# Feed-forward tail: residual loads, output stores and hidden scaling of the last two pipeline steps redistributed between buffers and engines

A Trainium2 kernel in raw Bass, reviewed for correctness before it was run.

## The reference

~~~python
import numpy as np
import jax
import jax.numpy as jnp
def _softmax(x, axis=-1):
    return jax.nn.softmax(x, axis=axis)
def _gelu(x):
    return jax.nn.gelu(x, approximate=True)
def _silu(x):
    return jax.nn.silu(x)
def _sigmoid(x):
    return jax.nn.sigmoid(x)
def _layernorm(x, axis=-1, eps=1e-05):
    m = jnp.mean(x, axis=axis, keepdims=True)
    v = jnp.var(x, axis=axis, keepdims=True)
    return (x - m) / jnp.sqrt(v + eps)
def _scatter_add(tgt, idx, src, axis=0):
    return tgt.at[idx].add(src)
def _segment_sum(src, seg, n):
    return jax.ops.segment_sum(src, seg, n)
kernel_name = 'mk_flamingo_gated_d1_seqx_r4_ea8c8d'
def setup_inputs(seed: int=0):
    np.random.seed(seed)
    _w = jnp.asarray
    def _rec_inputs():
        import jax
        import jax.numpy as jnp
        _rk = jax.random.key(seed)
        x = -0.000125 + 0.9999 * jax.random.normal(jax.random.fold_in(_rk, 1), (8, 256, 1024), jnp.float32)
        _lenS = 256 - jax.random.randint(jax.random.fold_in(_rk, 7), (8,), 0, max(1, 256 // 4) + 1, jnp.int32)
        _lenS2 = 256 - jax.random.randint(jax.random.fold_in(_rk, 8), (8,), 0, max(1, 256 // 4) + 1, jnp.int32)
        _ctx_4096P = jax.random.normal(jax.random.fold_in(_rk, 11), (8, 16, 1024), jnp.float32)
        _ctx_4096c = jax.random.dirichlet(jax.random.fold_in(_rk, 511), 0.3 * jnp.ones((16,), jnp.float32), (8, 256))
        _ctx_4096t = jnp.einsum('bsk,bkd->bsd', _ctx_4096c, _ctx_4096P)
        _ctx_4096t = _ctx_4096t * jax.lax.rsqrt(jnp.mean(jnp.square(_ctx_4096t)) + 1e-12) * 0.953939
        ctx_4096 = -1.52775e-05 + 0.999936 * (_ctx_4096t + 0.3 * jax.random.normal(jax.random.fold_in(_rk, 611), (8, 256, 1024), jnp.float32))
        _g = jax.random.normal(jax.random.fold_in(_rk, 9001), (2, 1), jnp.float32)
        _g = jnp.sign(_g) * jnp.maximum(jnp.abs(_g), 1.0) + (_g == 0) * 1.0
        g_xattn = _g[0]
        g_ffn = _g[1]
        return (x, ctx_4096, g_xattn, g_ffn)
    x, ctx_4096, g_xattn, g_ffn = _rec_inputs()
    def _L0_xattn_setup():
        import jax, jax.numpy as jnp
        import numpy as np
        H = 8
        C = 2
        def _autocorrelation(Q, K, V):
            B, L, D = Q.shape
            d = D // H
            q = Q.reshape(B, L, H, d).transpose(0, 2, 1, 3)
            k = K.reshape(B, L, H, d).transpose(0, 2, 1, 3)
            v = V.reshape(B, L, H, d).transpose(0, 2, 1, 3)
            qf = jnp.fft.fft(q, axis=2)
            kf = jnp.fft.fft(k, axis=2)
            corr = jnp.fft.ifft(qf * jnp.conj(kf), axis=2).real
            topk = int(C * np.log(L))
            w, idx = jax.lax.top_k(corr.transpose(0, 1, 3, 2), topk)
            w = jax.nn.softmax(w, axis=-1)
            pos = jnp.arange(L)[:, None]
            out = jnp.zeros_like(v)
            for i in range(topk):
                g = jnp.minimum(idx[:, :, None, :, i] + pos, L - 1)
                out = out + w[:, :, None, :, i] * jnp.take_along_axis(v, g, axis=2)
            return out.transpose(0, 2, 1, 3).reshape(B, L, D)
        key = jax.random.key(seed)
        k1, k2, k3 = jax.random.split(key, 3)
        B, L, D = (16, 128, 1024)
        Q = jax.random.normal(k1, (B, L, D), dtype=jnp.float32)
        K = jax.random.normal(k2, (B, L, D), dtype=jnp.float32)
        V = jax.random.normal(k3, (B, L, D), dtype=jnp.float32)
        return {'Q': Q, 'K': K, 'V': V}
    _L0_xattn_all = _L0_xattn_setup()
    _L0_xattn_in = {k: v for k, v in _L0_xattn_all.items() if k in ()}
    del _L0_xattn_all
    def _L0_ffn_setup():
        import jax, jax.numpy as jnp
        import numpy as np
        EPS = 1e-06
        QMAX = 127.0
        def _quant_act(x):
            s = jnp.max(jnp.abs(x), axis=-1, keepdims=True) / QMAX
            s = jnp.maximum(s, 1e-08)
            q = jnp.clip(jnp.round(x / s), -QMAX, QMAX)
            return (q, s)
        def _quant_w(W):
            ws = jnp.max(jnp.abs(W), axis=1, keepdims=True) / QMAX
            ws = jnp.maximum(ws, 1e-08)
            Wq = jnp.clip(jnp.round(W / ws), -QMAX, QMAX)
            return (Wq, ws)
        key = jax.random.key(seed)
        k1, k2, k3, k4, k5 = jax.random.split(key, 5)
        B, S, D, I = (4, 512, 1024, 2752)
        return {'hidden_states': jax.random.normal(k1, (B, S, D), dtype=jnp.float32), 'rmsnorm_weight': jax.random.uniform(k2, (D,), dtype=jnp.float32), 'Wg': jax.random.normal(k3, (I, D), dtype=jnp.float32) * 0.02, 'Wu': jax.random.normal(k4, (I, D), dtype=jnp.float32) * 0.02, 'Wd': jax.random.normal(k5, (D, I), dtype=jnp.float32) * 0.02}
    _L0_ffn_all = _L0_ffn_setup()
    _L0_ffn_in = {k: v for k, v in _L0_ffn_all.items() if k in ('rmsnorm_weight', 'Wg', 'Wu', 'Wd')}
    del _L0_ffn_all
    return {'x': x, 'ctx_4096': ctx_4096, 'g_xattn': g_xattn, 'g_ffn': g_ffn, 'L0_ffn_rmsnorm_weight': _L0_ffn_in['rmsnorm_weight'], 'L0_ffn_Wg': _L0_ffn_in['Wg'], 'L0_ffn_Wu': _L0_ffn_in['Wu'], 'L0_ffn_Wd': _L0_ffn_in['Wd']}
def reference(x, ctx_4096, g_xattn, g_ffn, L0_ffn_rmsnorm_weight, L0_ffn_Wg, L0_ffn_Wu, L0_ffn_Wd):
    import jax
    import jax.numpy as jnp
    def _L0_xattn_ref(Q, K, V):
        import jax, jax.numpy as jnp
        import numpy as np
        H = 8
        C = 2
        def _autocorrelation(Q, K, V):
            B, L, D = Q.shape
            d = D // H
            q = Q.reshape(B, L, H, d).transpose(0, 2, 1, 3)
            k = K.reshape(B, L, H, d).transpose(0, 2, 1, 3)
            v = V.reshape(B, L, H, d).transpose(0, 2, 1, 3)
            qf = jnp.fft.fft(q, axis=2)
            kf = jnp.fft.fft(k, axis=2)
            corr = jnp.fft.ifft(qf * jnp.conj(kf), axis=2).real
            topk = int(C * np.log(L))
            w, idx = jax.lax.top_k(corr.transpose(0, 1, 3, 2), topk)
            w = jax.nn.softmax(w, axis=-1)
            pos = jnp.arange(L)[:, None]
            out = jnp.zeros_like(v)
            for i in range(topk):
                g = jnp.minimum(idx[:, :, None, :, i] + pos, L - 1)
                out = out + w[:, :, None, :, i] * jnp.take_along_axis(v, g, axis=2)
            return out.transpose(0, 2, 1, 3).reshape(B, L, D)
        return _autocorrelation(Q, K, V)
    def _L0_ffn_ref(hidden_states, rmsnorm_weight, Wg, Wu, Wd):
        import jax, jax.numpy as jnp
        import numpy as np
        EPS = 1e-06
        QMAX = 127.0
        def _quant_act(x):
            s = jnp.max(jnp.abs(x), axis=-1, keepdims=True) / QMAX
            s = jnp.maximum(s, 1e-08)
            q = jnp.clip(jnp.round(x / s), -QMAX, QMAX)
            return (q, s)
        def _quant_w(W):
            ws = jnp.max(jnp.abs(W), axis=1, keepdims=True) / QMAX
            ws = jnp.maximum(ws, 1e-08)
            Wq = jnp.clip(jnp.round(W / ws), -QMAX, QMAX)
            return (Wq, ws)
        B, S, D = hidden_states.shape
        x = hidden_states.reshape(B * S, D)
        x = x * jax.lax.rsqrt(jnp.mean(x * x, axis=-1, keepdims=True) + EPS)
        x = x * rmsnorm_weight
        q, s = _quant_act(x)
        Wgq, wsg = _quant_w(Wg)
        Wuq, wsu = _quant_w(Wu)
        gate = jnp.einsum('td,id->ti', q, Wgq) * s * wsg.T
        up = jnp.einsum('td,id->ti', q, Wuq) * s * wsu.T
        h = jax.nn.silu(gate) * up
        q2, s2 = _quant_act(h)
        Wdq, wsd = _quant_w(Wd)
        out = jnp.einsum('ti,di->td', q2, Wdq) * s2 * wsd.T
        return out.reshape(B, S, D)
    x = x + jnp.tanh(g_xattn[0]) * _L0_xattn_ref(_layernorm(x, axis=-1), ctx_4096, ctx_4096)
    x = x + jnp.tanh(g_ffn[0]) * _L0_ffn_ref(_layernorm(x, axis=-1), L0_ffn_rmsnorm_weight, L0_ffn_Wg, L0_ffn_Wu, L0_ffn_Wd)
    return x
_drawn_inputs = setup_inputs
def setup_inputs(seed=0):
    import zlib
    import numpy as np
    out = dict(_drawn_inputs(seed))
    spreads = {}
    factors = {}
    for name, (base, spread) in spreads.items():
        noise = np.random.default_rng([zlib.crc32(name.encode()), seed]).standard_normal(out[name].shape)
        drawn = base * np.exp(spread * noise) if base else spread * noise
        out[name] = jnp.asarray(drawn.astype(out[name].dtype))
    for name, factor in factors.items():
        out[name] = (out[name] * factor).astype(out[name].dtype)
    return out
~~~

## The kernel before

This version passed the check below.

Parts that the change does not touch are left out, as marked.

~~~python
import math
from contextlib import ExitStack
import concourse.bass as bass
from concourse import mybir
from concourse.alu_op_type import AluOpType as ALU
F32 = mybir.dt.float32
BF16 = mybir.dt.bfloat16
ACT = mybir.ActivationFunctionType
AX_X = mybir.AxisListType.X
P = 128
HALF = 512
HEADS = HALF // P
MAGIC = 1.5 * 2.0 ** 23
QMAX = 127.0
TAKEN = -3.0e38
LN_EPS = 1e-5
RMS_EPS = 1e-6
STEP_USES = 22
BACK_USES = 12
RING = 4
C_FWD = 0
C_FWDU = 4 * P
C_INV = 8 * P
C_AGG = C_INV + 4 * P
C_SUM = C_AGG + 4 * P
C_IDENT = C_SUM + P
C_END = C_IDENT + P
def dft_constants():
    import numpy as np
    L = 2 * P
# ... lines 31 to 71 left out
def attention_and_weights(nc, sems, io, scratch):
    B, L, D = io["x"].shape
    I = io["wg"].shape[0]
    UNITS = 2 * B
    TOPK = int(2 * math.log(L))
    PER, ROWS = row_tiles(I, B)
    NK = D // P
    NI = -(-I // P)
    WD_HALF = NI // 2
    WD_GROUPS = [(0, 4), (4, 8), (8, 11)]
    assert L == 2 * P and D == 2 * HALF and len(ROWS) == 3 and NI == 22 and 8 < TOPK < 16
    ctx = ExitStack()
    with ctx:
        def sb(name, shape, dt=F32):
            return ctx.enter_context(nc.sbuf_tensor(name, shape, dt))
        def sem(name):
            return sems.enter_context(nc.semaphore(name))
# ... lines 89 to 102 left out
        QS = sb("QS", [P, 2, HALF])
        KS = [sb(f"KS{h}", [P, 2, 2, HALF]) for h in range(2)]
        US = [sb(f"US{h}", [P, 2, 2, HALF]) for h in range(2)]
        PT = sb("PT", [P, 2, 2, HALF])
        CR = sb("CR", [P, HEADS, L])
# ... lines 108 to 110 left out
        ODD = sb("ODD", [P, HEADS, P])
        Z = sb("Z", [P, HEADS])
        rz = sb("rz", [P, HEADS])
        R = sb("R", [P, HEADS, L])
        W = sb("W", [P, HEADS, L])
        WT = sb("WT", [P, 2, HALF])
        WS = sb("WS", [P, 2, 2, HALF])
# ... lines 118 to 132 left out
        bank = [ctx.enter_context(nc.psum_tensor(f"bank{i}", [P, 512], F32)) for i in range(RING)]
        corr = [ctx.enter_context(nc.psum_tensor(f"corr{i}", [P, HEADS, P], F32)) for i in range(2)]
        agg = [ctx.enter_context(nc.psum_tensor(f"agg{i}", [P, HALF], F32)) for i in range(2)]
# ... lines 136 to 195 left out
        class Step:
            def __init__(self, s, h, batch, front=True, back=True):
# ... lines 198 to 200 left out
                first_wt = 6 if front else 0
                self.at = {"fwd": 0, "wt": first_wt, "wfwd": first_wt + 2, "fwdu": 12 if back else 6,
                           "tw": 16 if front else 6}
                self.back_batch = batch if h == 1 else batch - 1
                self.static = isinstance(s, int)
            def use(self, kind, i):
                n = self.at[kind] + i
                return self.first_use + n, bank[(self.first_bank + n) % RING]
            def more_fronts(self):
                return not (self.static and self.s >= UNITS - 1)
        def steps(eng):
            yield Step(0, 0, 0, back=False)
# ... lines 213 to 220 left out
        c_d = io["ctx"].rearrange("b (t p) d -> b p t d", p=P)
        x1_d = scratch["x1"].rearrange("b (t p) d -> b p t d", p=P)
        wgu_d = [io[n].rearrange("(b r) d -> b r d", r=PER) for n in ("wg", "wu")]
        wd_d = io["wd"].rearrange("(b p) i -> b p i", p=P)
# ... lines 225 to 230 left out
        def _(sp):
# ... lines 232 to 243 left out
            for q in steps(sp):
                s, h, batch = q.s, q.h, q.batch
                if q.front:
                    if q.more_fronts():
# ... lines 248 to 254 left out
                        if h == 1:
                            sp.wait_ge(wdq_done, batch + 1)
                            sp.sem_inc(held, 1)
                        load_weights(1 - h, batch if h == 0 else batch + 1)
                        sp.wait_ge(u_done, s)
                        sp.sem_inc(held, 1)
                        if h == 0:
                            load_ctx(1, batch)
                        else:
                            load_ctx(0, batch + 1)
                    sp.wait_ge(x1_out[h], 16 * batch)
# ... lines 266 to 274 left out
                if q.back:
# ... lines 276 to 282 left out
                    sp.sem_inc(held, 1)
                    sp.dma_start(x1_d[q.back_batch, :, :, hb * HALF:(hb + 1) * HALF],
                                 xr[hb][:, :, :]).then_inc(x1_out[hb], 16)
            for h in range(2):
# ... lines 287 to 291 left out
        def _(pool):
# ... lines 293 to 310 left out
            for q in steps(pool):
                s, h, batch = q.s, q.h, q.batch
                if h == 1 and q.more_fronts():
                    row_rstd(batch + 1)
                if q.back:
# ... lines 316 to 320 left out
                    for k in (1, 0):
                        pool.tensor_tensor(S0[:, k], S0[:, k], S1[:, k], ALU.add).then_inc(add_done, 1)
                if q.front and q.more_fronts():
                    pool.wait_ge(ring_full, q.use("fwd", 5)[0] + 1)
                    fold(s + 1, 1 - h, batch if h == 0 else batch + 1)
                if q.front:
                    if h == 0:
# ... lines 328 to 333 left out
                    for k, (o, n) in enumerate(ROWS):
                        pool.wait_ge(y_done, 3 * s + k + 1)
                        pool.sem_inc(held, 1)
                        pool.tensor_scalar(wq[k][0:n, :], wrow[h][k][0:n, :], -MAGIC, 1.0, ALU.add, ALU.mult).then_inc(wq_done, 1)
# ... lines 338 to 342 left out
        def _(act):
# ... lines 344 to 349 left out
            def empty(q, kind, i, out, src=None):
                n, b = q.use(kind, i)
                act.wait_ge(ring_full, n + 1)
                act.activation(out, b[:, :] if src is None else src(b), ACT.Copy).then_inc(ring_free, 1)
            def empty_weights(q, g):
                if g == 0:
                    act.wait_ge(stage_out, 16 * (q.s - 1))
                    act.wait_ge(stage_d_out, 16 * (q.s - 1))
                if g < 3:
                    o, n = ROWS[g]
                    empty(q, "tw", g, stage[:, :, o:o + n],
                          lambda b: b[:, :].bitcast(BF16).rearrange("p (k r) -> p k r", r=P)[:, :, 0:n])
                else:
                    a, e = WD_GROUPS[g - 3]
                    empty(q, "tw", g, stage_d[:, a:e, :],
                          lambda b: b[:, :].bitcast(BF16)[:, 0:(e - a) * P].rearrange("p (k r) -> p k r", r=P))
            def round_rows(h, k):
                n = ROWS[k][1]
                act.activation(wrow[h][k][0:n, :], wrow[h][k][0:n, :], ACT.Identity,
                               bias=magic[0:n, 0:1], scale=rw[h][0:n, k:k + 1]).then_inc(y_done, 1)
            act.wait_ge(set_up, 5)
            normalise(0, 0, 0)
# ... lines 372 to 375 left out
            for q in steps(act):
# ... lines 377 to 386 left out
                if q.back:
                    for i in range(2):
                        empty(q, "wt", i, WT[:, i, :])
                if q.front and q.back:
                    act.wait_ge(rw_done, s + 1)
                    round_rows(h, 0)
# ... lines 393 to 397 left out
                if q.front:
                    act.wait_ge(corr_done, 2 * s + 1)
                    act.activation(ODD[:, :, :], corr[1][:, :, :], ACT.Copy).then_inc(odd_done, 1)
                    if q.more_fronts():
                        normalise(s + 1, 1 - h, batch if h == 0 else batch + 1)
                    for i in range(4):
                        empty(q, "fwdu", i, US[h][:, i // 2, i % 2, :])
# ... lines 405 to 410 left out
                if q.front:
                    if not q.back:
                        act.wait_ge(rw_done, s + 1)
                        round_rows(h, 0)
# ... lines 415 to 421 left out
        def _(dve):
# ... lines 423 to 436 left out
            def weight_scales(s, h, batch):
                seen = 7 * batch + (4 if h == 1 else 0)
                if h == 0:
                    dve.wait_ge(wd_in, 16 * (batch + 1))
                    dve.tensor_reduce(am[:, 3:4], wd[:, :], AX_X, ALU.max,
                                      apply_absolute_value=True).then_inc(am_done, 1)
                for k, (o, n) in enumerate(ROWS):
                    dve.wait_ge(w_in[h][k], 16 * (batch + 1))
                    dve.tensor_reduce(am[0:n, k:k + 1], wrow[h][k][0:n, :], AX_X, ALU.max,
                                      apply_absolute_value=True).then_inc(am_done, 1)
                n = 4 if h == 0 else 3
                dve.wait_ge(ws_out[h], (64 - 16 * h) * batch)
                dve.wait_ge(am_done, seen + n)
# ... lines 450 to 455 left out
            for q in steps(dve):
                s, h, batch = q.s, q.h, q.batch
                if q.front:
# ... lines 459 to 462 left out
                    for k in range(2):
                        dve.wait_ge(ring_free, q.use("fwd", 3 + 2 * k)[0] + 1)
                        dve.tensor_tensor(PT[:, k], QS[:, :, :], KS[h][:, k], ALU.mult).then_inc(prod_done, 1)
                    if not q.back:
                        weight_scales(s, h, batch)
                    if h == 1 and q.more_fronts():
                        row_stats(batch + 1)
                if q.back:
# ... lines 471 to 522 left out
        def _(pe):
            def ring(q, kind, i):
                n, b = q.use(kind, i)
                if not (isinstance(n, int) and n < RING):
                    pe.wait_ge(ring_free, n + 1 - RING)
                return b
            def transpose_weights(q, g):
# ... lines 530 to 533 left out
                if g < 3:
                    n = ROWS[g][1]
                    for k in range(NK):
                        mm = pe.transpose(b[:, k, 0:n], wq[g][0:n, k * P:(k + 1) * P], identb[0:n, 0:n])
                else:
                    a, e = WD_GROUPS[g - 3]
                    for k in range(a, e):
# ... lines 541 to 545 left out
            for q in steps(pe):
                s, h, batch = q.s, q.h, q.batch
                if q.front:
                    pe.wait_ge(fold_done, 4 * (s + 1))
                    for i in range(6):
                        src = qf if i < 2 else kf
                        pe.matmul(ring(q, "fwd", i)[:, :], fwd((0, 1, 0, 1, 2, 3)[i]), src[:, i % 2, :],
                                  start=True, stop=True).then_inc(ring_full, 1)
# ... lines 554 to 598 left out
def feed_forward(nc, sems, io, scratch, out):
    B, L, D = io["x"].shape
    I = io["wg"].shape[0]
    NK = D // P
    NI = -(-I // P)
    LAST = I - (NI - 1) * P
    PER, _ = row_tiles(I, B)
    ctx = ExitStack()
    with ctx:
        def sb(name, shape, dt=F32):
            return ctx.enter_context(nc.sbuf_tensor(name, shape, dt))
        def sem(name):
            return sems.enter_context(nc.semaphore("f_" + name))
# ... lines 612 to 614 left out
        hid = [sb(f"hid{i}", [P, NI, L]) for i in range(2)]
        xin = sb("xin", [P, D])
        qrow = sb("qrow", [P, 2, D], BF16)
        qT = sb("qT", [P, NK, L], BF16)
        res = sb("res", [P, D])
        wn = sb("wn", [P, D])
        wsd = sb("wsd", [P, D])
# ... lines 622 to 655 left out
        bank = [ctx.enter_context(nc.psum_tensor(f"gu{i}", [P, 2, L], F32)) for i in range(RING)]
        down = [ctx.enter_context(nc.psum_tensor(f"down{i}", [P, HALF], F32)) for i in range(3)]
        misc = ctx.enter_context(nc.psum_tensor("misc", [P, 512], F32))
# ... lines 659 to 663 left out
        x_in = sem("x_in")
        x_second_in = sem("x_second_in")
        res_in = sem("res_in")
        y_out = sem("y_out")
        set_up = sem("set_up")
        ident_done = sem("ident_done")
        gate_done = sem("gate_done")
        prep = {n: sem("p_" + n) for n in ("bn", "mv", "veps", "rstd", "ms", "ms2", "r2", "a", "u", "amx", "smax", "s",
                                           "rs", "sc", "y", "q")}
        dgs_done = sem("dgs_done")
# ... lines 674 to 680 left out
        mx_done = sem("mx_done")
        scaled_done = sem("scaled_done")
        magic_done = sem("magic_done")
        q2_done = sem("q2_done")
# ... lines 685 to 689 left out
        dgr_done = sem("dgr_done")
        down_full = sem("down_full")
        down_scaled = sem("down_scaled")
        y_done = sem("y_done")
        x1_d = scratch["x1"].rearrange("b (t p) d -> b t p d", p=P)
        out_d = out.rearrange("b (t p) d -> b t p d", p=P)
        def rows(i):
            return P if i < NI - 1 else LAST
        def q2(par, i):
            return hid[par][:, i, :].bitcast(BF16).rearrange("p (t k) -> p t k", t=2)[:, :, 0:P]
        class Step:
            def __init__(self, b, par, hidden=True, down=True, more=True):
                self.b, self.par, self.hidden, self.down, self.more = b, par, hidden, down, more
                self.first_bank = 2 * par
            def use(self, i):
                return NI * self.b + i, bank[(self.first_bank + i) % RING]
        def down_bank(q, quarter):
            if quarter == 3:
                return down[1] if q.hidden else misc
            return down[quarter]
        def steps(eng):
            yield Step(0, 0, down=False)
            yield Step(1, 1)
            yield Step(2, 0)
            with eng.Fori(1, (B - 2) // 2) as k:
                yield Step(2 * k + 1, 1)
                yield Step(2 * k + 2, 0)
            yield Step(B - 1, 1, more=False)
            yield Step(B, 0, hidden=False, more=False)
        def misc_use(b, n):
            if n < 3:
                return n + 1 if isinstance(b, int) and b == 0 else 5 * b - 1 + n
            return 5 * b + n + 1 if isinstance(b, int) and b == B - 1 else 5 * b + n + 4
        PREP_FROM = (2, 12)
        block = ctx.enter_context(nc.Block())
        @block.sync
        def _(sp):
            def load_x(b, t):
                if not (isinstance(b, int) and b == 0):
                    sp.wait_ge(prep["q"], 2 * b + t)
                    sp.sem_inc(held, 1)
                sp.dma_start(xin[:, :], x1_d[b, t]).then_inc(x_in, 16)
            load_x(0, 0)
            sp.dma_start(wn[:, :], io["w_rms"].partition_broadcast(P)).then_inc(const_in, 16)
            sp.dma_start(identf[:, :], io["const"][:, C_IDENT:C_END]).then_inc(const_in, 16)
            sp.dma_start(gf, io["g_f"].partition_broadcast(P)).then_inc(const_in, 16)
            sp.dma_start(res[:, :], x1_d[0, 1]).then_inc(x_second_in, 16)
            sp.wait_ge(set_up, 4)
            full = (NI - 1) * P
            for half, src in enumerate((scratch["ws_g"], scratch["ws_u"])):
                cols = slice(half * P, (half + 1) * P)
                sp.dma_start(rb[0:NI - 1, cols], src[0:full].rearrange("(n p) -> n p", p=P)).then_inc(scale_in, 16)
                sp.dma_start(rb[NI - 1:NI, half * P:half * P + LAST],
                             src[full:I].rearrange("(o p) -> o p", o=1)).then_inc(scale_in, 16)
            for c in range(B):
                for tile, src in ((wgT, scratch["wT_g"]), (wuT, scratch["wT_u"])):
                    sp.dma_start(tile[:, :, c * PER:(c + 1) * PER], src[:, :, c * PER:(c + 1) * PER]).then_inc(gu_in[c], 16)
            load_x(1, 0)
            sp.dma_start(wdT[:, :, :], scratch["wT_d"]).then_inc(wd_in, 16)
            sp.dma_start(wsd[:, :], scratch["ws_d"].partition_broadcast(P)).then_inc(wd_in, 16)
            for q in steps(sp):
                b = q.b
                if q.more:
                    if not (isinstance(b, int) and b == 0):
                        load_x(b + 1, 0)
                    load_x(b + 1, 1)
                if q.down and q.hidden:
                    for t in range(2):
                        if not (isinstance(b, int) and b == 1 and t == 0):
                            sp.wait_ge(y_out, 16 * (2 * (b - 1) + t))
                            sp.sem_inc(held, 1)
                        sp.dma_start(res[:, :], x1_d[b - 1, t]).then_inc(res_in, 16)
                        sp.wait_ge(y_done, 4 * (b - 1) + 2 * t + 2)
                        sp.sem_inc(held, 1)
                        sp.dma_start(out_d[b - 1, t], res[:, :]).then_inc(y_out, 16)
                if not q.hidden:
                    sp.wait_ge(y_out, 16 * 2 * (B - 1))
                    sp.dma_start(res[:, :], x1_d[B - 1, 0]).then_inc(res_in, 16)
                    sp.wait_ge(prep["q"], 2 * B)
                    sp.dma_start(xin[:, :], x1_d[B - 1, 1]).then_inc(x_second_in, 16)
                    for quarter in range(4):
                        t, c = quarter // 2, quarter % 2
                        cols = slice(c * HALF, (c + 1) * HALF)
                        sp.wait_ge(y_done, 4 * (B - 1) + quarter + 1)
                        sp.dma_start(out_d[B - 1, t, :, cols], (xin if t else res)[:, cols]).then_inc(y_out, 16)
            sp.wait_ge(y_out, 16 * (2 * B + 2))
        @block.gpsimd
        def _(pool):
            pool.memset(rb[:, :], 0.0).then_inc(set_up, 1)
            pool.memset(minus_half, -0.5).then_inc(set_up, 1)
            pool.memset(magic, MAGIC).then_inc(set_up, 1)
            pool.memset(ones[:, :], 1.0).then_inc(set_up, 1)
            pool.wait_ge(set_up, 4)
            def layer_norm_root(n):
                pool.wait_ge(prep["veps"], n + 1)
                pool.tensor_tensor(rstd, veps, minus_half, ALU.pow).then_inc(prep["rstd"], 1)
            def rms_norm_root(n):
                pool.wait_ge(prep["ms2"], n + 1)
                pool.tensor_tensor(r2, ms2, minus_half, ALU.pow).then_inc(prep["r2"], 1)
            def scale_hidden(b, par, i):
                t = hid[par][0:rows(i), i, :]
                pool.tensor_tensor(t, t, rb[0:rows(i), :], ALU.mult).then_inc(scaled_done, 1)
            def take_magic_off(b, par, i):
                n = rows(i)
                pool.wait_ge(magic_done, NI * b + i + 1)
                pool.sem_inc(held, 1)
                pool.tensor_scalar(q2(par, i)[0:n, :, :], hid[par][0:n, i, :].rearrange("p (t k) -> p t k", t=2),
                                   -MAGIC, 1.0, ALU.add, ALU.mult).then_inc(q2_done, 1)
            def round_input(n, t, buf):
                pool.wait_ge(prep["y"], n + 1)
                pool.sem_inc(held, 1)
                pool.tensor_scalar(qrow[:, t, :], buf[:, :], -MAGIC, 1.0, ALU.add, ALU.mult).then_inc(prep["q"], 1)
            for n in range(2):
                layer_norm_root(n)
                rms_norm_root(n)
                round_input(n, n, res if n else xin)
            for q in steps(pool):
                b, par = q.b, q.par
                if q.down:
                    pool.wait_ge(misc_free, misc_use(b - 1, 4) + 1)
                for i in range(NI + 1):
                    if q.down and q.hidden and i < NI:
                        scale_hidden(b - 1, 1 - par, i)
                    if q.down and i > 0:
                        take_magic_off(b - 1, 1 - par, i - 1)
                    if q.more:
                        for t in range(2):
                            n = 2 * (b + 1) + t
                            if i == PREP_FROM[t] + 1:
                                layer_norm_root(n)
                            if i == PREP_FROM[t] + 4:
                                rms_norm_root(n)
                            if i == PREP_FROM[t] + 7:
                                round_input(n, t, xin)
        @block.scalar
        def _(act):
            def round_input(n, buf):
                act.wait_ge(prep["sc"], n + 1)
                act.activation(buf[:, :], buf[:, :], ACT.Identity, bias=magic, scale=sc).then_inc(prep["y"], 1)
            def empty_misc(b, n, out, src):
                act.wait_ge(misc_full, misc_use(b, n) + 1)
                act.activation(out, src, ACT.Copy).then_inc(misc_free, 1)
            def empty_input(b, par):
                empty_misc(b, 0, sbc[par][:, :], misc[:, 0:L])
                for t in range(2):
                    empty_misc(b, 1 + t, qT[:, :, t * P:(t + 1) * P],
                               misc[:, :].bitcast(BF16).rearrange("p (k r) -> p k r", r=P))
            def magnitude(q, i):
                n = rows(i)
                act.wait_ge(hid_done, NI * q.b + i + 1)
                act.activation(gs[i % 3][0:n, :], hid[q.par][0:n, i, :], ACT.Abs).then_inc(abs_done, 1)
            act.wait_ge(const_in, 48)
            act.activation(identb[:, :], identf[:, :], ACT.Copy).then_inc(ident_done, 1)
            act.activation(gt, gf, ACT.Tanh).then_inc(gate_done, 1)
            act.wait_ge(set_up, 4)
            act.wait_ge(misc_full, 1)
            act.activation(wsgu[:, :, :], misc[:, 0:2 * NI].rearrange("p (h n) -> p h n", h=2), ACT.Copy).then_inc(misc_free, 1)
            round_input(0, xin)
            round_input(1, res)
            empty_input(0, 0)
            for q in steps(act):
                b, par = q.b, q.par
                for i in range(NI):
                    n = rows(i)
                    if q.hidden:
                        act.wait_ge(gs_done, NI * b + i + 1)
                        act.activation(gs[i % 3][0:n, :], gs[i % 3][0:n, :], ACT.Silu,
                                       scale=wsg[0:n, i:i + 1]).then_inc(si_done, 1)
                    if q.down:
                        act.wait_ge(scaled_done, NI * (b - 1) + i + 1)
                        t = hid[1 - par][0:n, i, :]
                        act.activation(t, t, ACT.Identity, bias=magic[0:n, :]).then_inc(magic_done, 1)
                    if q.hidden and i > 0:
                        magnitude(q, i - 1)
                    if q.more and i - 6 in PREP_FROM:
                        round_input(2 * (b + 1) + PREP_FROM.index(i - 6), xin)
                if q.hidden:
                    magnitude(q, NI - 1)
                if q.more:
                    empty_input(b + 1, 1 - par)
                if q.hidden:
                    empty_misc(b, 4, rb[:, :], misc[:, 0:L])
        @block.vector
        def _(dve):
# ... lines 874 to 876 left out
            def prepare(n, t, par, piece, buf):
                if piece == 0:
                    for c in range(2):
                        dve.bn_stats(bn[:, c, :], buf[:, c * HALF:(c + 1) * HALF]).then_inc(prep["bn"], 1)
                    dve.wait_ge(prep["bn"], 2 * (n + 1))
                    dve.sem_inc(held, 1)
                    link(dve.bn_aggr(mv, bn), prep["mv"], n + 1)
                    dve.tensor_scalar(veps, mv[:, 1:2], LN_EPS, None, ALU.add).then_inc(prep["veps"], 1)
                if piece == 1:
                    dve.scalar_tensor_tensor(out=buf[:, :], in0=buf[:, :], scalar=mv[:, 0:1], in1=wn[:, :],
                                             op0=ALU.subtract, op1=ALU.mult).then_inc(prep["u"], 1)
                if piece == 2:
                    dve.wait_ge(prep["u"], n + 1)
                    dve.tensor_reduce(amx, buf[:, :], AX_X, ALU.max, apply_absolute_value=True).then_inc(prep["amx"], 1)
                if piece == 3:
                    dve.wait_ge(prep["rstd"], n + 1)
                    link(dve.scalar_tensor_tensor(out=ms, in0=mv[:, 1:2], scalar=rstd, in1=rstd,
                                                  op0=ALU.mult, op1=ALU.mult), prep["ms"], n + 1)
                    dve.tensor_scalar(ms2, ms, RMS_EPS, None, ALU.add).then_inc(prep["ms2"], 1)
                if piece == 4:
                    dve.wait_ge(prep["r2"], n + 1)
                    link(dve.tensor_tensor(a_, rstd, r2, ALU.mult), prep["a"], n + 1)
                    dve.wait_ge(prep["amx"], n + 1)
                    link(dve.tensor_tensor(smax, amx, a_, ALU.mult), prep["smax"], n + 1)
                    s = scol[par][:, t:t + 1]
                    link(dve.tensor_scalar(s, smax, 1.0 / QMAX, 1e-8, ALU.mult, ALU.max), prep["s"], n + 1)
                    link(dve.reciprocal(rs, s), prep["rs"], n + 1)
                    dve.tensor_tensor(sc, a_, rs, ALU.mult).then_inc(prep["sc"], 1)
                    dve.tensor_scalar(dg[:, t, :], identf[:, :], s, None, ALU.mult).then_inc(dgs_done, 1)
            def hidden(q, i):
                b, par, n = q.b, q.par, rows(i)
                use, bk = q.use(i)
                dve.wait_ge(si_done, use + 1)
                t = hid[par][0:n, i, :]
                dve.scalar_tensor_tensor(out=t, in0=bk[0:n, 1, :], scalar=wsu[0:n, i:i + 1], in1=gs[i % 3][0:n, :],
                                         op0=ALU.mult, op1=ALU.mult).then_inc(hid_done, 1)
            def running_max(q, i):
                n = rows(i)
                dve.wait_ge(abs_done, NI * q.b + i + 1)
                if i == 0:
                    dve.tensor_copy(mx[:, :], gs[0][:, :]).then_inc(mx_done, 1)
                else:
                    dve.wait_ge(mx_done, NI * q.b + i)
                    dve.tensor_tensor(mx[0:n, :], gs[i % 3][0:n, :], mx[0:n, :], ALU.max).then_inc(mx_done, 1)
            def project_out(q, quarter):
                b, par = q.b - 1, 1 - q.par
                t, c = quarter // 2, quarter % 2
                n = 4 * b + quarter
                bk = down_bank(q, quarter)
                x1 = xin if t == 1 and not q.hidden else res
                cols = slice(c * HALF, (c + 1) * HALF)
                dve.wait_ge(down_full, n + 1)
                link(dve.scalar_tensor_tensor(out=bk[:, :], in0=bk[:, :], scalar=s2g[par][:, t:t + 1],
                                              in1=wsd[:, cols], op0=ALU.mult, op1=ALU.mult), down_scaled, n + 1)
                if x1 is xin:
                    dve.wait_ge(x_second_in, 32)
                else:
                    dve.wait_ge(res_in, 16 * (2 * b + t + 1))
                dve.tensor_tensor(x1[:, cols], bk[:, :], x1[:, cols], ALU.add).then_inc(y_done, 1)
            PIECE_AT = {0: 0, 1: 1, 2: 2, 3: 3, 5: 4}
            dve.wait_ge(const_in, 48)
            dve.wait_ge(set_up, 4)
            for t in range(2):
                dve.wait_ge(x_second_in if t else x_in, 16)
                for piece in range(5):
                    prepare(t, t, 0, piece, res if t else xin)
            dve.wait_ge(misc_free, 1)
            for q in steps(dve):
                b, par = q.b, q.par
                if q.down:
                    dve.wait_ge(misc_free, misc_use(b - 1, 4) + 1)
                if q.hidden:
                    dve.wait_ge(misc_free, misc_use(b, 0) + 1)
                if not q.hidden:
                    for i in range(NI):
                        t = hid[1 - par][0:rows(i), i, :]
                        dve.tensor_tensor(t, t, rb[0:rows(i), :], ALU.mult).then_inc(scaled_done, 1)
                for i in range(NI + 2):
                    if q.hidden and i < NI:
                        n = rows(i)
                        use, bk = q.use(i)
                        if i > 2:
                            dve.wait_ge(mx_done, use - 2)
                        elif not (isinstance(b, int) and b == 0):
                            dve.wait_ge(mx_done, NI * b)
                        dve.wait_ge(gu_full, use + 1)
                        dve.tensor_tensor(gs[i % 3][0:n, :], bk[0:n, 0, :], sbc[par][0:n, :], ALU.mult).then_inc(gs_done, 1)
                    if q.hidden and 0 < i <= NI:
                        hidden(q, i - 1)
                    if q.hidden and i > 1:
                        running_max(q, i - 2)
                    if q.more:
                        for t in range(2):
                            if i - PREP_FROM[t] in PIECE_AT:
                                n = 2 * (b + 1) + t
                                piece = PIECE_AT[i - PREP_FROM[t]]
                                if piece == 0:
                                    dve.wait_ge(x_in, 16 * n)
                                prepare(n, t, 1 - par, piece, xin)
                if q.down:
                    dve.wait_ge(wd_in, 32)
                    project_out(q, 0)
                if q.hidden:
                    s = scol[par]
                    dve.wait_ge(misc_full, misc_use(b, 3) + 1)
                    link(dve.tensor_reduce(hm, misc[:, 0:L].rearrange("p (t k) -> p t k", t=2), AX_X, ALU.max),
                         misc_free, misc_use(b, 3) + 1)
                    link(dve.tensor_tensor(s2raw, hm, s, ALU.mult), s2raw_done, b + 1)
# ... lines 985 to 990 left out
                    link(dve.tensor_scalar(s2g[par], s2, gt, None, ALU.mult), s2g_done, b + 1)
                if q.down:
                    for quarter in range(1, 4):
                        project_out(q, quarter)
        @block.tensor
        def _(pe):
# ... lines 997 to 1002 left out
            def transpose_input(b, t):
                pe.wait_ge(prep["q"], 2 * b + t + 1)
                misc_wait(b, 1 + t)
                for k in range(NK):
                    mm = pe.transpose(misc[:, :].bitcast(BF16)[:, k * P:(k + 1) * P],
                                      qrow[:, t, k * P:(k + 1) * P], identb[:, :])
                mm.then_inc(misc_full, 1)
            def down_project(q, quarter, first=0, end=NI):
                b, par = q.b - 1, 1 - q.par
                t, c = quarter // 2, quarter % 2
                bk = down_bank(q, quarter)
                if first == 0:
                    pe.wait_ge(y_done, 4 * b + 2 if quarter == 3 and q.hidden else 4 * b)
                for i in range(first, end):
                    if quarter == 0:
                        pe.wait_ge(q2_done, NI * b + i + 1)
                    n = rows(i)
# ... lines 1020 to 1034 left out
            for q in steps(pe):
                b, par = q.b, q.par
                if q.hidden:
                    pe.wait_ge(misc_free, misc_use(b, 2) + 1)
                    for i in range(NI):
                        n = rows(i)
                        if isinstance(b, int) and b == 0:
                            pe.wait_ge(gu_in[(i * P + n - 1) // PER], 32)
                        use, bk = q.use(i)
                        if not (isinstance(b, int) and b == 0 and i < RING):
                            pe.wait_ge(hid_done, use + 1 - RING)
                        for j, wT in enumerate((wgT, wuT)):
# ... lines 1047 to 1049 left out
                        mm.then_inc(gu_full, 1)
                if not q.hidden:
                    pe.wait_ge(misc_free, misc_use(b - 1, 4) + 1)
                    for i in range(NI // 2):
                        for quarter in range(4):
                            down_project(q, quarter, i, i + 1)
                    for quarter in range(4):
                        down_project(q, quarter, NI // 2, NI)
                    break
                if q.more:
                    spread_s(b + 1)
                if q.down:
                    pe.wait_ge(wd_in, 32)
                    down_project(q, 0)
                if q.more:
                    transpose_input(b + 1, 0)
                if q.down:
                    down_project(q, 1, 0, NI // 2)
                if q.more:
                    transpose_input(b + 1, 1)
                if q.down:
                    down_project(q, 1, NI // 2, NI)
                if q.hidden:
                    pe.wait_ge(mx_done, NI * (b + 1))
                    misc_wait(b, 3)
                    for t in range(2):
                        mm = pe.transpose(misc[:, t * P:(t + 1) * P], mx[:, t * P:(t + 1) * P], identf[:, :])
                    mm.then_inc(misc_full, 1)
                if q.down:
                    down_project(q, 2)
                if q.hidden:
                    pe.wait_ge(dgr_done, 2 * (b + 1))
                    misc_wait(b, 4)
                    pe.matmul(misc[:, 0:L], ones[:, :], dg[:, :, :], start=True, stop=True).then_inc(misc_full, 1)
                if q.down:
                    down_project(q, 3)
def program(nc, io, out):
    B, L, D = io["x"].shape
    I = io["wg"].shape[0]
    def internal(name, shape, dt=F32):
        return nc.dram_tensor(name, shape, dt, kind="Internal").ap()
    scratch = {
        "x1": internal("x1", (B, L, D)),
        "ws_g": internal("ws_g", (I,)), "ws_u": internal("ws_u", (I,)), "ws_d": internal("ws_d", (D,)),
        "wT_g": internal("wT_g", (P, D // P, I), BF16), "wT_u": internal("wT_u", (P, D // P, I), BF16),
# ... lines 1095 to 1099 left out
INPUTS = {"x": "x", "ctx": "ctx_4096", "g_x": "g_xattn", "g_f": "g_ffn", "w_rms": "L0_ffn_rmsnorm_weight",
          "wg": "L0_ffn_Wg", "wu": "L0_ffn_Wu", "wd": "L0_ffn_Wd"}
def kernel(**inputs):
# ... lines 1103 to 1108 left out
    io = {k[3:]: nc.dram_tensor(k, a.shape, mybir.dt.from_np(a.dtype), kind="ExternalInput").ap()
          for k, a in arrays.items()}
    out = nc.dram_tensor("out", inputs["x"].shape, F32, kind="ExternalOutput").ap()
# ... lines 1112 to 1115 left out
~~~

## The change

The last two pipeline steps no longer prepare a new input, so `xin` is not needed for that there. The change uses it as a second residual buffer: in both steps the second row tile's residual goes to `xin` and the first one's to `res`, so the tiles need not take turns in `res`. In the final step the first `POOL_LAST` hidden tiles are scaled on GpSimd and the rest on the Vector engine, which shares out a stretch the Vector engine used to do alone.

~~~diff
--- before.py
+++ after.py
@@ -719,8 +719,9 @@
         def misc_use(b, n):
             if n < 3:
                 return n + 1 if isinstance(b, int) and b == 0 else 5 * b - 1 + n
             return 5 * b + n + 1 if isinstance(b, int) and b == B - 1 else 5 * b + n + 4
+        POOL_LAST = 6
         PREP_FROM = (2, 12)
         block = ctx.enter_context(nc.Block())
         @block.sync
         def _(sp):
@@ -752,27 +753,35 @@
                 if q.more:
                     if not (isinstance(b, int) and b == 0):
                         load_x(b + 1, 0)
                     load_x(b + 1, 1)
-                if q.down and q.hidden:
+                if q.down and q.more:
                     for t in range(2):
                         if not (isinstance(b, int) and b == 1 and t == 0):
                             sp.wait_ge(y_out, 16 * (2 * (b - 1) + t))
                             sp.sem_inc(held, 1)
                         sp.dma_start(res[:, :], x1_d[b - 1, t]).then_inc(res_in, 16)
                         sp.wait_ge(y_done, 4 * (b - 1) + 2 * t + 2)
                         sp.sem_inc(held, 1)
                         sp.dma_start(out_d[b - 1, t], res[:, :]).then_inc(y_out, 16)
+                if not q.more:
+                    if not q.hidden:
+                        sp.wait_ge(y_out, 16 * 2 * (b - 1))
+                    else:
+                        sp.wait_ge(prep["q"], 2 * B)
+                    sp.dma_start(xin[:, :], x1_d[b - 1, 1]).then_inc(x_second_in, 16)
+                    sp.wait_ge(y_out, 16 * 2 * (b - 1))
+                    sp.dma_start(res[:, :], x1_d[b - 1, 0]).then_inc(res_in, 16)
+                if q.hidden and not q.more:
+                    for t in range(2):
+                        sp.wait_ge(y_done, 4 * (b - 1) + 2 * t + 2)
+                        sp.dma_start(out_d[b - 1, t], (xin if t else res)[:, :]).then_inc(y_out, 16)
                 if not q.hidden:
-                    sp.wait_ge(y_out, 16 * 2 * (B - 1))
-                    sp.dma_start(res[:, :], x1_d[B - 1, 0]).then_inc(res_in, 16)
-                    sp.wait_ge(prep["q"], 2 * B)
-                    sp.dma_start(xin[:, :], x1_d[B - 1, 1]).then_inc(x_second_in, 16)
                     for quarter in range(4):
                         t, c = quarter // 2, quarter % 2
                         cols = slice(c * HALF, (c + 1) * HALF)
-                        sp.wait_ge(y_done, 4 * (B - 1) + quarter + 1)
-                        sp.dma_start(out_d[B - 1, t, :, cols], (xin if t else res)[:, cols]).then_inc(y_out, 16)
+                        sp.wait_ge(y_done, 4 * (b - 1) + quarter + 1)
+                        sp.dma_start(out_d[b - 1, t, :, cols], (xin if t else res)[:, cols]).then_inc(y_out, 16)
             sp.wait_ge(y_out, 16 * (2 * B + 2))
         @block.gpsimd
         def _(pool):
             pool.memset(rb[:, :], 0.0).then_inc(set_up, 1)
@@ -807,9 +816,9 @@
                 b, par = q.b, q.par
                 if q.down:
                     pool.wait_ge(misc_free, misc_use(b - 1, 4) + 1)
                 for i in range(NI + 1):
-                    if q.down and q.hidden and i < NI:
+                    if q.down and i < (NI if q.hidden else POOL_LAST):
                         scale_hidden(b - 1, 1 - par, i)
                     if q.down and i > 0:
                         take_magic_off(b - 1, 1 - par, i - 1)
                     if q.more:
@@ -922,15 +931,15 @@
                 b, par = q.b - 1, 1 - q.par
                 t, c = quarter // 2, quarter % 2
                 n = 4 * b + quarter
                 bk = down_bank(q, quarter)
-                x1 = xin if t == 1 and not q.hidden else res
+                x1 = xin if t == 1 and not q.more else res
                 cols = slice(c * HALF, (c + 1) * HALF)
                 dve.wait_ge(down_full, n + 1)
                 link(dve.scalar_tensor_tensor(out=bk[:, :], in0=bk[:, :], scalar=s2g[par][:, t:t + 1],
                                               in1=wsd[:, cols], op0=ALU.mult, op1=ALU.mult), down_scaled, n + 1)
                 if x1 is xin:
-                    dve.wait_ge(x_second_in, 32)
+                    dve.wait_ge(x_second_in, 32 if q.hidden else 48)
                 else:
                     dve.wait_ge(res_in, 16 * (2 * b + t + 1))
                 dve.tensor_tensor(x1[:, cols], bk[:, :], x1[:, cols], ALU.add).then_inc(y_done, 1)
             PIECE_AT = {0: 0, 1: 1, 2: 2, 3: 3, 5: 4}
@@ -947,9 +956,10 @@
                     dve.wait_ge(misc_free, misc_use(b - 1, 4) + 1)
                 if q.hidden:
                     dve.wait_ge(misc_free, misc_use(b, 0) + 1)
                 if not q.hidden:
-                    for i in range(NI):
+                    dve.wait_ge(scaled_done, NI * (b - 1) + POOL_LAST)
+                    for i in range(POOL_LAST, NI):
                         t = hid[1 - par][0:rows(i), i, :]
                         dve.tensor_tensor(t, t, rb[0:rows(i), :], ALU.mult).then_inc(scaled_done, 1)
                 for i in range(NI + 2):
                     if q.hidden and i < NI:
~~~

## The check

The check is the build for the chip, then a run in the instruction-level simulator with its race detector on. The run must end, and the outputs must be finite and agree with the reference within bounds. The ways it can end:

A. it passes
B. a data race: two accesses to the same memory (SBUF, PSUM or DRAM) that nothing orders, a PSUM bank conflict among them
C. a semaphore race: a wait that different increments can meet, or an increment or clear that is not ordered with a wait and can change what the wait sees
D. deadlock or hang: instructions wait on each other for ever, whether the build finds the cycle, the simulator stops, or the run times out
E. NaN or inf turns up in an output or on the way
F. wrong values: finite, but they differ from the reference by more than the check allows
G. a read of memory that was never written or still holds another tile's data, or an access out of bounds
H. the build refuses the kernel: no space, an operand or instruction that the hardware rules do not allow, or a check of the builder such as low-precision accumulation
I. the chip stops the program with an error

## The review, before the run

Numbers used: B = 8 and NI = 22. The steps are b = 0 (no down), 1 to 6 (full; 3 to 6 come from the `Fori`), 7 (`more=False`) and 8 (`hidden=False, more=False`).

**`res_in`, counted over every step.** The sync engine is its only producer in the code shown.
- `if q.down and q.more:` now covers b = 1 to 6, two loads each. That is 12 DMAs, so 192.
- The new `if not q.more:` block issues one `res` load at b = 7 (208) and one at b = 8 (224). The total is 14 DMAs, 224.
- The consumer in `project_out` is unchanged: `dve.wait_ge(res_in, 16 * (2 * b + t + 1))`, with b = `q.b - 1`.
- At q.b = 7, t = 0 it asks for 16 * 13 = 208, which is met. Tile t = 1 now takes `xin` and skips this wait.
- At q.b = 8, t = 0 it asks for 16 * 15 = 240. Only 224 ever arrives.

Before the change, steps 1 to 7 made 14 loads and the last step one more, exactly 240. Batch 6's second tile has moved to `x_second_in`, so `res_in` has one increment fewer, but the formula still counts two loads for each earlier batch.

The Vector engine therefore stops in quarter 0 of the last step, before its `y_done` increment. The sync engine then waits at `sp.wait_ge(y_done, 4 * (b - 1) + quarter + 1)` for 29, while `y_done` stays at 28. Neither can move.

**`x_second_in`.** It gets 16 at start, 32 at b = 7 and 48 at b = 8. The wait `32 if q.hidden else 48` matches. The third load is issued only after `y_out` reaches 224, which follows the Vector engine's use of the second.

**`y_out`.** It is 192 after b = 6, 224 after the two stores of b = 7, and 288 after four quarter stores. The waits are 192, 224 and `16 * (2 * B + 2)` = 288. Each asks for every store issued so far, so a partial DMA count cannot satisfy one early.

**`xin` reuse.** At b = 7 the load waits `prep["q"]` >= 16. This is the last rounding of batch 7, downstream of the Vector and Scalar accesses in the preparation chain. At b = 8 it waits `y_out` >= 224, so the store of batch 6 from `xin` has landed. Safe.

**`res` reuse.** Both tail loads wait until all earlier stores are out. The store at b = 7 waits `y_done` 26 and the `xin` store waits 28, matching quarters 0 to 1 and 2 to 3. Safe.

**`scaled_done` split.** GpSimd raises it from 154 to 160 for tiles 0 to 5. The Vector engine waits for `NI * (b - 1) + POOL_LAST` = 160 before scaling tile 6, so the two engines' increments cannot mix. Scalar's wait for tile i always means tile i. GpSimd interleaves `take_magic_off`, which needs only earlier tiles' `magic_done`, so there is no cycle.

**`rb` and `hid`.** GpSimd keeps `pool.wait_ge(misc_free, misc_use(b - 1, 4) + 1)`, which orders it after Scalar's write of `rb` and after the hidden tiles were finished. The two engines scale disjoint `hid` tiles and only read `rb`.

**PSUM, shapes and numerics.** `down_bank`, the tensor engine's waits and the operand shapes are unchanged. The scaling is the same multiply on another engine. GpSimd touches only SBUF.

The place that deserves least trust is the `res_in` threshold at q.b = 8. None of the orderings above shows a race that would be reported before the run stops there.

Chances: A 2%, B 1%, C 1%, D 94%, E 0.5%, F 0.5%, G 0.5%, H 0.3%, I 0.2%.

Forecast: D.

## The result

The version deadlocked.

~~~text
DeadlockException: Deadlock detected!
simulate(): machine quiescent with 7 timeline(s) still parked — deadlock:
  core 0 I-2759: parked on SemWait { wait: SyncWait { sync_type: semaphore, id: 215, ant_name: Some("f_y_done"), wait_mode: sem_ge_imm, wait_value: Some(29), wait_reg: None }, receive_overhead_ns: 0 }
  core 0 I-6358: parked on SemWait { wait: SyncWait { sync_type: semaphore, id: 174, ant_name: Some("f_res_in"), wait_mode: sem_ge_imm, wait_value: Some(240), wait_reg: None }, receive_overhead_ns: 7 }
  core 0 I-6360: parked on DeviceAcquire { device: Engine { engine: DVE, component: WAIT_STAGE }, role: OTHER, parts: DeviceParts { mask: 65535, mode: 0 } }
  core 0 I-6362: parked on DeviceAcquire { device: Engine { engine: DVE, component: WAIT_STAGE }, role: OTHER, parts: DeviceParts { mask: 65535, mode: 0 } }
  core 0 I-9735: parked on SemWait { wait: SyncWait { sync_type: semaphore, id: 97, ant_name: Some("barrier_Pool_Activation_PE_DVE_SP_release"), wait_mode: sem_ge_imm, wait_value: Some(1), wait_reg: None }, receive_overhead_ns: 4 }
  core 0 I-9737: parked on SemWait { wait: SyncWait { sync_type: semaphore, id: 97, ant_name: Some("barrier_Pool_Activation_PE_DVE_SP_release"), wait_mode: sem_ge_imm, wait_value: Some(1), wait_reg: None }, receive_overhead_ns: 12 }
  core 0 I-9743: parked on SemWait { wait: SyncWait { sync_type: semaphore, id: 96, ant_name: Some("barrier_Pool_Activation_PE_DVE_SP_gather"), wait_mode: sem_ge_imm, wait_value: Some(4), wait_reg: None }, receive_overhead_ns: 8 }
  The program has branches, so an instruction said to be still to come may never run.
  Core 0: DVE is stuck at I-6358 (TensorTensor, kernel.py:944): f_res_in (Sem174) is 224 and must be >= 240. Everything found on this core that adds to it has run; SP I-2757 (DMACopy, kernel.py:773) is the last in program order.
  Core 0: PL is stuck at I-9743 (EventSemaphore, just after kernel.py:805): barrier_Pool_Activation_PE_DVE_SP_gather (Sem96) is 2 and must be >= 4. SP I-9740 (Drain, just after kernel.py:783) would add 1, but comes 5 instructions after I-2759, where SP is stuck; 1 more instruction would add to it.
  Core 0: SP is stuck at I-2759 (DMACopy, kernel.py:783): f_y_done (Sem215) is 28 and must be >= 29. DVE I-6358 (TensorTensor, kernel.py:944) would add 1, but DVE is stuck at it; 3 more instructions would add to it.
  Core 0: ACT is stuck at I-9735 (EventSemaphore, just after kernel.py:870): barrier_Pool_Activation_PE_DVE_SP_release (Sem97) is 0 and must be >= 1. PL I-9744 (EventSemaphore) would add 4, but comes 1 instruction after I-9743, where PL is stuck.
[cut]
~~~

## The repair

A later version passed the same check. Against the failing version:

~~~diff
--- before.py
+++ after.py
@@ -934,19 +934,19 @@
                 bk = down_bank(q, quarter)
                 x1 = xin if t == 1 and not q.more else res
                 cols = slice(c * HALF, (c + 1) * HALF)
                 dve.wait_ge(down_full, n + 1)
                 link(dve.scalar_tensor_tensor(out=bk[:, :], in0=bk[:, :], scalar=s2g[par][:, t:t + 1],
                                               in1=wsd[:, cols], op0=ALU.mult, op1=ALU.mult), down_scaled, n + 1)
                 if x1 is xin:
                     dve.wait_ge(x_second_in, 32 if q.hidden else 48)
                 else:
-                    dve.wait_ge(res_in, 16 * (2 * b + t + 1))
+                    dve.wait_ge(res_in, 16 * (2 * b + t + (1 if q.hidden else 0)))
                 dve.tensor_tensor(x1[:, cols], bk[:, :], x1[:, cols], ALU.add).then_inc(y_done, 1)
             PIECE_AT = {0: 0, 1: 1, 2: 2, 3: 3, 5: 4}
             dve.wait_ge(const_in, 48)
             dve.wait_ge(set_up, 4)
             for t in range(2):
                 dve.wait_ge(x_second_in if t else x_in, 16)
                 for piece in range(5):
                     prepare(t, t, 0, piece, res if t else xin)
             dve.wait_ge(misc_free, 1)
~~~

## Why

**The fault.** The change moves one load from one semaphore to another, but a wait still counts it under the old one. With B = 8, the lines are these.

- `if q.down and q.more:` replaces `if q.down and q.hidden:`. The two-loads-per-step block now runs for steps 1 to 6 instead of 1 to 7.
- The new `if not q.more:` block, run in steps 7 and 8, loads the second row tile into `xin` and signals `x_second_in`. Only its `res` load signals `res_in`.
- `dve.wait_ge(res_in, 16 * (2 * b + t + 1))` in `project_out` is left as it was. Its `2 * b` assumes two `res_in` loads for every earlier batch.

**The arithmetic.** Twelve loads in steps 1 to 6 bring `res_in` to 192. The load of step 7 makes 208 and that of step 8 makes 224.

In step 7 the Vector engine works on batch 6. For t = 0 it waits for 16 * 13 = 208, which is met, and t = 1 takes the `xin` branch. Seven batches are then done, so `y_done` is 28.

In step 8 it works on batch 7. For t = 0 the wait is 16 * 15 = 240. Batch 6 put only one load on `res_in`, so the value stays at 224. Before the change there were 14 loads in steps 1 to 7 and one in step 8, exactly 240.

**The message.** On the sync engine, the `res` load (I-2757, kernel.py:773) comes before the first quarter store (I-2759, kernel.py:783). The load has run. The tool says of `f_res_in` that "Everything found on this core that adds to it has run" and names I-2757 as the last in program order. No producer is left, the omitted lines included.

The Vector engine is parked at I-6358 (kernel.py:944), the addition that would raise `y_done` to 29. The sync engine at I-2759 waits for that 29. So the root is a count that can never be reached, and the sync engine is stuck behind it. It is not a cycle, since the Vector engine waits for nothing the sync engine still has to do. The scalar and GpSimd engines are parked in the closing barrier, and the two other Vector instructions wait behind I-6358.

**The repair.** Its one changed line is `dve.wait_ge(res_in, 16 * (2 * b + t + (1 if q.hidden else 0)))`. Steps 1 to 7 keep their old thresholds, because `q.hidden` is true there. In step 8 only t = 0 reaches the line, and it asks for 16 * 14 = 224.

This cures the fault. 224 is the total of all 14 loads, so it cannot be reached before the last `res` load has fully landed. The Vector engine still adds only after its residual is present. The wait is corrected to the real count, not dropped.

The rest of the change is untouched by the repair: the `x_second_in` thresholds, the store order, the `POOL_LAST` split and the loads. The later version passed the same check with all of it, so with the threshold corrected none of it causes a failure there. The moved load is part of the deadlock only in that the old threshold still counted it.

**Not settled.** The output is cut, and I-9737 is not tied to an engine in the part printed. Counting the `xin` load of step 7 on `res_in` as well would bring the total to 240, but that load is issued before the step's `res` load, so the wait for 208 could be met before the `res` load has landed; it would not be a safe repair, and it is not run.

## On a chip

The chip would hang as well: the code issues 14 loads on `res_in`, each worth 16, and the Vector engine waits for 240 where 224 is the most that can arrive. The Trainium skill's "Debugging Trainium Hangs" page lists unsatisfiable semaphore waits as a cause of kernel hangs, which end in an execution timeout; no chip run is shown.

## The review in hindsight

The review was right about the letter, the place and the numbers: `res_in` at 224 against 240, and `y_done` at 28 against 29, are both in the tool's message.

The step that decided it was counting the producers of `res_in` over every pipeline step and setting the total against the unchanged formula: "At q.b = 8, t = 0 it asks for 16 * 15 = 240. Only 224 ever arrives." Checking step 7 alone would have reassured, since 208 is met there. The loss shows only one step later, because the formula counts the loads of earlier batches.

It limited its count to "its only producer in the code shown". The tool's report that everything adding to the semaphore had run closes that reservation. The places it declared safe (`x_second_in`, `y_out`, buffer reuse and the `scaled_done` split) stand unchanged in the version that passed. No real flaw shows in it.

## What to carry to other kernels

When a change moves a transfer to another buffer with its own semaphore, recount both semaphores over every step, including the peeled first and last ones. A threshold linear in the step number assumes a fixed count of increments per earlier step, so one step that signals elsewhere can break the steps after it even where its own wait is met. Check the last wait on each semaphore against the total of all its increments: here that single comparison for `res_in`, 224 against 240, shows the hang.
